# A change to a kernel

A Trainium2 kernel in raw Bass. Each change is traced through the code before it is run; then its result is given, and at the end why.

## The inputs

The reference program's inputs, by name, type and shape:

~~~text
r_dense_features: float32 [2048, 128]
ids: int32 [2048, 26]
tbl_0: float32 [1250, 128]
tbl_1: float32 [12500, 128]
tbl_2: float32 [1250, 128]
tbl_3: float32 [1250, 128]
tbl_4: float32 [125000, 128]
tbl_5: float32 [1250, 128]
tbl_6: float32 [1000, 128]
tbl_7: float32 [1000, 128]
tbl_8: float32 [1250, 128]
tbl_9: float32 [1000, 128]
tbl_10: float32 [12500, 128]
tbl_11: float32 [12500, 128]
tbl_12: float32 [1000, 128]
tbl_13: float32 [1250, 128]
tbl_14: float32 [1000, 128]
tbl_15: float32 [1000, 128]
tbl_16: float32 [1250, 128]
tbl_17: float32 [1000, 128]
tbl_18: float32 [1000, 128]
tbl_19: float32 [1250, 128]
tbl_20: float32 [1000, 128]
tbl_21: float32 [1000, 128]
tbl_22: float32 [12500, 128]
tbl_23: float32 [1250, 128]
tbl_24: float32 [12500, 128]
tbl_25: float32 [12500, 128]
W_top1: float32 [479, 512]
b_top1: float32 [512]
W_top2: float32 [512, 256]
b_top2: float32 [256]
W_top3: float32 [256, 1]
~~~

## The kernel

This version passes the check below. Parts that the changes do not touch are left out, as marked.

~~~python
import concourse.bass as bass
from concourse import mybir
from contextlib import ExitStack
BATCH = 2048
DIM = 128
TABLE_ROWS = [1250, 12500, 1250, 1250, 125000, 1250, 1000, 1000, 1250, 1000, 12500, 12500, 1000,
              1250, 1000, 1000, 1250, 1000, 1000, 1250, 1000, 1000, 12500, 1250, 12500, 12500]
N_TABLES = len(TABLE_ROWS)
FEATURES = N_TABLES + 1
HIDDEN1 = 512
HIDDEN2 = 256
TILE = 128
N_TILES = BATCH // TILE
SLOTS = 2
GROUPS = N_TILES // SLOTS
GCOLS = SLOTS * TILE
LAST = GROUPS - 1
N_ONEHOT = 10
ONEHOTS = [N_ONEHOT] * GROUPS
SMALL = min(TABLE_ROWS)
ONEHOT_TABLES = [f for f in range(N_TABLES) if TABLE_ROWS[f] == SMALL][:N_ONEHOT]
TABLE_ORDER = [f for f in range(N_TABLES) if f not in ONEHOT_TABLES] + ONEHOT_TABLES
N_RESIDENT = min(ONEHOTS)
GATHERED_TABLES = TABLE_ORDER[:N_TABLES - N_RESIDENT]
N_GATHERED = len(GATHERED_TABLES)
SPLIT = 1 + N_TABLES - N_ONEHOT
OH_ROWS = 8
OH_PARTS = SMALL // OH_ROWS
ONEHOT_BUFS = 3
AHEAD = 2
SHARED = ONEHOT_BUFS - 1
LATE_TABLES = 2
N_SPLIT = N_ONEHOT - LATE_TABLES
LOAD_PARTS = 112
PER_BANK = 512 // TILE
BATCHES = [[min(PER_BANK, N_TABLES - x - i) for i in range(0, N_TABLES - x, PER_BANK)] for x in ONEHOTS]
BATCH_SIZES = [size for q in range(GROUPS) for b in range(SLOTS) for size in BATCHES[q]]
EMB_SLOTS = 6
PACK = 4
GMM = TILE // PACK
CHUNK = 8
CHUNKS = GMM // CHUNK
PAIR_G = FEATURES - 1
HALVES = 2
PER_HALF = PACK // HALVES
ROWS = 128 // HALVES
GRAM_M = PER_HALF * PAIR_G
LAST_ROWS = 128 // PACK
GRAM_ROWS = (HALVES - 1) * ROWS + GRAM_M
PER_PAIR = 2
ONEHOTS_AT = [sum(ONEHOTS[:q]) for q in range(GROUPS + 1)]
COPIES_AT = [sum(-(-x // 2) for x in ONEHOTS[:q]) for q in range(GROUPS + 1)]
BATCHES_AT = [SLOTS * sum(len(sizes) for sizes in BATCHES[:q]) for q in range(GROUPS + 1)]
BLOCK = 3
PAIR_KT = 3
BLOCKS = [(0, 0, 0), (12, 0, 78), (24, 0, 120),
          (3, 1, 0), (15, 1, 69), (18, 1, 102),
          (6, 2, 0), (9, 2, 60), (21, 2, 111)]
KT_BLOCKS = [[m for m in BLOCKS if m[1] == kt] for kt in range(PAIR_KT)]
BLOCKS.sort()
KT_ROWS = [127, 126, 126, 128]
BIAS_ROW = 126
KT1 = PAIR_KT + 1
M1 = HIDDEN1 // 128
M2 = HIDDEN2 // 128
N_MOVES = len(BLOCKS)
def block_size(f):
    return min(BLOCK, PAIR_G - f), PAIR_G - f
def pair_row(f, g):
    place = [0] + [t + 1 for t in TABLE_ORDER]
    i, j = sorted((place[f], place[g + 1]))
    return i * (2 * FEATURES - i - 1) // 2 + j - i - 1
def first_table(q):
    return N_ONEHOT - ONEHOTS[q]
def table_of(q, i):
    return (N_SPLIT + i) % N_ONEHOT if q == 0 else first_table(q) + i
def onehot_place(q, i):
    return i % ONEHOT_BUFS if i % ONEHOT_BUFS == SHARED else (i % ONEHOT_BUFS + q) % SHARED
def place_free(q, i):
    if i >= ONEHOT_BUFS:
        return ONEHOTS_AT[q] + i - ONEHOT_BUFS + 1
    if q == 0:
        return 0
    return ONEHOTS_AT[q - 1] + 1 + max(k for k in range(ONEHOTS[q - 1]) if onehot_place(q - 1, k) == onehot_place(q, i))
def early_onehots(q):
    return 1 if q == 2 else 2
def batch_at(q, b, i=0):
    return BATCHES_AT[q] + b * len(BATCHES[q]) + i
def batch_slot(n):
    slot = n % EMB_SLOTS
    return slot, sum(BATCH_SIZES[k] for k in range(slot, n + 1, EMB_SLOTS))
def bank_uses(bank, n):
    return len(range(bank, n, 2))
def batches_after(q, i):
    n = len(BATCHES[q])
    return [k for k in range(n) if max(0, ONEHOTS[q] - 1 - n + k) == i]
def build(nc, dense_t, ids, ids_t, tables, w1, w2, b2, w3, scratch, out):
# ... lines 98 to 100 left out
    ALU = mybir.AluOpType
    ACT = mybir.ActivationFunctionType
# ... lines 103 to 105 left out
    with ctx:
        def sb(name, shape, dt=fp32):
            return ctx.enter_context(nc.sbuf_tensor(name, shape, dt))
        def pb(name, shape):
            return ctx.enter_context(nc.psum_tensor(name, shape, fp32))
        def sem(name):
            return ctx.enter_context(nc.semaphore(name))
        def over(name, shape):
            with nc.sbuf_tensor(name + "_raw", shape, fp32) as raw:
                pass
            return raw, sb(name + "_low", shape, fp32r)
        def under(name, shape):
            return ctx2.enter_context(nc.sbuf_tensor(name, shape, fp32))
# ... lines 119 to 130 left out
        x1 = sb("x1", [128, KT1, GCOLS])
        with nc.sbuf_tensor("ids_cast", [N_ONEHOT, GCOLS], fp32r) as ids_cast:
            pass
        x1_high = sb("x1_high", [128, KT1, GCOLS], fp32r)
        x1_low = sb("x1_low", [128, KT1, GCOLS], fp32r)
# ... lines 136 to 148 left out
        with ExitStack() as ctx3:
            h1_high = ctx3.enter_context(nc.sbuf_tensor("h1_high", [128, M1, GCOLS], fp32r))
            h1_low = ctx3.enter_context(nc.sbuf_tensor("h1_low", [128, M1, GCOLS], fp32r))
        onehot_shared = sb("onehot_shared", [128, OH_ROWS, GCOLS], fp32r)
        onehots = [onehot_own[:, k, :, :] for k in range(SHARED)] + [onehot_shared[:, :, :]]
        ps_t = [pb(f"ps_t{i}", [128, PER_BANK * TILE]) for i in range(2)]
        ps_p = [pb(f"ps_p{i}", [128, PER_PAIR * GCOLS]) for i in range(2)]
        gram_banks = pb("gram_banks", [128, 2, CHUNK, 512 // CHUNK])
        ps_g = [gram_banks[:, i, :, :] for i in range(2)]
        ps_m = [pb(f"ps_m{i}", [128, 512]) for i in range(2)]
        ps_y = ps_m[1][:, 0:SLOTS]
        ps_rows = ps_m[0][:, 512 - OH_ROWS:]
        ids_loaded = sem("ids_loaded")
        first_ids_loaded = sem("first_ids_loaded")
# ... lines 163 to 167 left out
        dense_low = sem("dense_low")
# ... lines 169 to 176 left out
        table_loaded = [sem(f"table_loaded{i}") for i in range(N_ONEHOT)]
        table_high_made = sem("table_high_made")
        table_low_made = sem("table_low_made")
        table_in_bank = [sem(f"table_in_bank{h}") for h in range(2)]
        weights_loaded = [sem(f"weights_loaded{i}") for i in range(2)]
        late_high_made = sem("late_high_made")
        late_low_made = sem("late_low_made")
        onehot_made = sem("onehot_made")
        onehot_used = sem("onehot_used")
        products_copied = sem("products_copied")
        transposed = sem("transposed")
        bank_copied = [sem(f"bank_copied{i}") for i in range(2)]
        gram_made = sem("gram_made")
        gram_copied = sem("gram_copied")
        last_gram_copied = [sem(f"last_gram_copied{i}") for i in range(2)]
        gram_stored = [sem(f"gram_stored{b}") for b in range(SLOTS)]
        x1_packed = sem("x1_packed")
        x1_high_made = sem("x1_high_made")
        x1_low_made = sem("x1_low_made")
        h1_made = sem("h1_made")
        h1_high_made = sem("h1_high_made")
        h1_low_made = sem("h1_low_made")
        h2_made = sem("h2_made")
        h2_copied = sem("h2_copied")
        h2_scaled = sem("h2_scaled")
        h2_summed = sem("h2_summed")
        y_made = sem("y_made")
        y_copied = sem("y_copied")
        last_x1_packed = [[sem(f"last_x1_packed{b}_{kt}") for kt in range(PAIR_KT)] for b in range(SLOTS)]
        last_x1_pool = [sem(f"last_x1_pool{kt}") for kt in range(PAIR_KT)]
        last_x1_high = sem("last_x1_high")
        last_x1_low = sem("last_x1_low")
        last_h1_made = sem("last_h1_made")
        last_h1_high = sem("last_h1_high")
        last_h1_low = sem("last_h1_low")
        last_h2_made = sem("last_h2_made")
        last_h2_copied = [sem(f"last_h2_copied{m}") for m in range(M2)]
        out_stored = sem("out_stored")
        def features(f, n, b=None):
            pairs = TILE // PER_HALF
            m = slice(0, SLOTS * pairs) if b is None else slice(b * pairs, (b + 1) * pairs)
            return featT[:, m, f:f + n, :].rearrange("d m f i -> d f m i")
        def onehot_rows(q, i, n):
            at = i % PER_PAIR * GCOLS
            return ps_p[(COPIES_AT[q] + i // PER_PAIR) % 2][:, at:at + n * GCOLS]
        def transposed_batch(q, b, i):
            n = batch_at(q, b, i)
            k = BATCH_SIZES[n]
            src = ps_t[n % 2][:, 0:k * TILE]
            return features(1 + i * PER_BANK, k, b), src.rearrange("d (f m i) -> d f m i", f=k, i=PER_HALF)
        def tile_cols(b):
            return slice(b * TILE, (b + 1) * TILE)
        def gram_copy(b, c):
            n = b * CHUNKS + c
            src = ps_g[n % 2][0:GRAM_ROWS, :, 0:GRAM_M].rearrange("p k (g i) -> p i g k", i=PER_HALF)
            return gram[:, b, :, :, c * CHUNK:(c + 1) * CHUNK], src
        def last_gram_copy(c, s):
            at = s * GMM + c * CHUNK
            src = ps_g[c % 2][s * LAST_ROWS:s * LAST_ROWS + PAIR_G, :, 0:PAIR_G]
            return last_gram[:, :, at:at + CHUNK], src.rearrange("f k g -> f g k")
        def stored_block(q, b, j):
            at = b * TILE + j * GMM
            first, i = j // PER_HALF * ROWS, j % PER_HALF
            return scratch[q % 2, :, :, at:at + GMM], gram[first + i:first + GRAM_M:PER_HALF, b, i, :, :]
        def packed_block(q, cols, f, kt, row):
            n, g = block_size(f)
            return x1[row:row + n * g, kt, cols], scratch[q % 2, f:f + n, f:PAIR_G, cols]
        def last_block(f, kt, row):
            n, g = block_size(f)
            return x1[row:row + n * g, kt, tile_cols(1)], last_gram[f:f + n, f:PAIR_G, :]
        def h_bank(m):
            return ps_m[m % 2][:, 0:GCOLS]
        last_h1_banks = [ps[:, 0:GCOLS] for ps in ps_t + ps_m]
        last_h2_banks = [ps_p[m][:, 0:GCOLS] for m in range(M2)]
        last_y_banks = [ps_g[b][:, 0, 0:2] for b in range(SLOTS)]
        last_y = gram_banks[:, :, 0, 0:2].rearrange("p b u -> p u b")
        table_banks = [ps_g[h][0:OH_PARTS, :, :].rearrange("p k n -> p (k n)") for h in range(2)]
        table_halves = [slice(h * PER_BANK * TILE, (h + 1) * PER_BANK * TILE) for h in range(2)]
        weights = [(w1.rearrange("(k p) n -> p k n", p=128), w1_raw, w1_high, w1_low),
                   (w2.rearrange("(k p) n -> p k n", p=128), w2_raw, w2_high, w2_low)]
        WEIGHT_PARTS = [(0, k, k + 1) for k in range(KT1)] + [(1, k, k + 2) for k in range(0, M1, 2)]
        WEIGHTS_AFTER, WEIGHTS_AHEAD = [3, 5, 7, 9], [3, 5, 8, 9]
        N_LATE = 2 * LATE_TABLES + len(WEIGHT_PARTS)
        def late_table(n):
            table, part = N_SPLIT + n // 2, table_halves[n % 2]
            return (ps_m[1][0:OH_PARTS, :], table_raw[:, table, part], table_high[:, table, part],
                    table_low[:, table, part])
        def late_weights(n):
            w, first, last = WEIGHT_PARTS[n]
            _, raw, high, low = weights[w]
            k = slice(first, last)
            return (ps_m[1][:, :].rearrange("p (k n) -> p k n", k=last - first), raw[:, k, :], high[:, k, :],
                    low[:, k, :])
        def group_ids(q, first, last):
            src = ids_t[q:q + 1, first * GCOLS:last * GCOLS].to_broadcast([128, (last - first) * GCOLS])
            return ids_by_table[:, first:last, :].rearrange("p i s -> p (i s)"), src
        block = ctx.enter_context(nc.Block())
        @block.sync
        def _(sp):
            def load_ids(q, part):
                first, last = ((0, ONEHOT_BUFS), (ONEHOT_BUFS, ONEHOTS[q]))[part]
                at = first_table(q)
                sp.dma_start(*group_ids(q, at + first, at + last)).then_inc(group_ids_loaded[part], 16)
            sp.dma_start(ids_all[:, :, :].rearrange("p t f -> p (t f)"), ids_v).then_inc(ids_loaded, 16)
            for i in range(N_ONEHOT):
                table = table_of(0, i)
                src = tables[ONEHOT_TABLES[table]].rearrange("(p k) d -> p (k d)", k=OH_ROWS)
                for p in (slice(0, LOAD_PARTS), slice(LOAD_PARTS, OH_PARTS)):
                    sp.dma_start(table_raw[p, table, :], src[p, :]).then_inc(table_loaded[table], 16)
            sp.wait_ge(ids_casted, 1)
            load_ids(1, 0)
            for n, (src, raw, _, _) in enumerate(weights):
                sp.dma_start(raw[:, :, :], src).then_inc(weights_loaded[n], 16)
            load_ids(1, 1)
            def store_gram(q, b):
                sp.wait_ge(gram_copied, CHUNKS * (SLOTS * q + b + 1))
                if q > 1:
                    sp.wait_ge(x1_packed, 16 * N_MOVES * (q - 1))
                for j in range(PACK):
                    sp.dma_start(*stored_block(q, b, j)).then_inc(gram_stored[b], 16)
            def pack_x1(q):
                if q > 0:
                    sp.wait_ge(x1_high_made, q)
                    sp.wait_ge(x1_low_made, q)
                for b in range(SLOTS):
                    sp.wait_ge(gram_stored[b], 16 * PACK * (q + 1))
                for move in BLOCKS:
                    sp.dma_start(*packed_block(q, slice(0, GCOLS), *move)).then_inc(x1_packed, 16)
            def load_dense(q):
                sp.wait_ge(dense_copied, q)
                sp.wait_ge(dense_high, q)
                sp.wait_ge(dense_low, q)
                sp.dma_start(x1[:, PAIR_KT, :], dense_t[:, q * GCOLS:(q + 1) * GCOLS]).then_inc(dense_loaded, 16)
            for q in range(LAST):
                if q > 0:
                    sp.wait_ge(onehot_made, ONEHOTS_AT[q] + ONEHOT_BUFS)
                    load_ids(q + 1, 0)
                    sp.wait_ge(onehot_made, ONEHOTS_AT[q + 1])
                    load_ids(q + 1, 1)
                store_gram(q, 0)
# ... lines 317 to 319 left out
            store_gram(LAST, 0)
            sp.wait_ge(x1_high_made, LAST)
            sp.wait_ge(x1_low_made, LAST)
            sp.wait_ge(gram_stored[0], 16 * PACK * GROUPS)
            for kt in range(PAIR_KT - 1):
# ... lines 325 to 334 left out
        def _(pool):
# ... lines 336 to 342 left out
            for t in range(N_TILES):
                q, b = t // SLOTS, t % SLOTS
                for i, size in enumerate(BATCHES[q]):
# ... lines 346 to 349 left out
                    for k in range(size):
# ... lines 351 to 354 left out
                        ).then_inc(gathered[slot], 16)
            pool.wait_ge(x1_high_made, LAST)
            pool.wait_ge(x1_low_made, LAST)
            pool.wait_ge(gram_stored[0], 16 * PACK * GROUPS)
            for move in KT_BLOCKS[PAIR_KT - 1]:
                pool.dma_start(*packed_block(LAST, tile_cols(0), *move)).then_inc(last_x1_packed[0][PAIR_KT - 1], 16)
            pool.wait_ge(last_gram_copied[0], CHUNKS)
            pool.wait_ge(last_gram_copied[1], CHUNKS)
# ... lines 363 to 365 left out
        def _(pe):
            def spread_ids(i):
                table = table_of(0, i)
                nc.tensor.matmul(ps_m[i % 2][:, 0:GCOLS], ident_r[:, table:table + 1].to_broadcast([N_ONEHOT, 128]),
                                 ids_cast[:, :], start=True, stop=True).then_inc(ids_spread, 1)
            def onehot_product(q, i):
# ... lines 372 to 383 left out
                if q == 1 and table >= N_SPLIT:
                    pe.wait_ge(late_low_made, 2 * (table - N_SPLIT + 1))
                pe.wait_ge(onehot_made, n + 1)
                for k in range(OH_ROWS):
                    dims = slice(k * DIM, (k + 1) * DIM)
# ... lines 389 to 397 left out
                if q == 0 and i + 3 < ONEHOTS[0]:
                    pe.wait_ge(onehot_made, n + 2)
                    spread_ids(i + 3)
            def transpose_batch(q, b, i):
                n = batch_at(q, b, i)
                slot, count = batch_slot(n)
                pe.wait_ge(gathered[slot], 16 * count)
                if n >= 2:
                    pe.wait_ge(bank_copied[n % 2], bank_uses(n % 2, n))
                for k in range(BATCH_SIZES[n]):
                    last = nc.tensor.transpose(ps_t[n % 2][:, k * TILE:(k + 1) * TILE], emb[:, slot, k, :], ident[:, :])
                last.then_inc(transposed, 1)
            def products_and_transposes(q, first=0):
                for i in range(first, ONEHOTS[q]):
                    onehot_product(q, i)
                    for k in batches_after(q, i):
                        transpose_batch(q, 0, k)
            def features_ready(q, b):
                for bank in range(2):
                    pe.wait_ge(bank_copied[bank], bank_uses(bank, batch_at(q, b + 1)))
                if b == 0:
                    pe.wait_ge(dense_copied, q + 1)
                    pe.wait_ge(products_copied, COPIES_AT[q + 1])
            def keep_busy(n):
                for _ in range(n):
                    nc.tensor.matmul(ps_p[1][:, 0:128], ident[:, :], ident[:, :], start=True, stop=True)
            def gram_products(buffer, first):
                for k in range(CHUNK):
                    for h in range(HALVES):
                        m, rows = (first + k) * HALVES + h, slice(h * ROWS, h * ROWS + GRAM_M)
                        last = nc.tensor.matmul(ps_g[buffer][rows, k, 0:GRAM_M],
                                                featT[:, m, 0:PAIR_G, :].rearrange("d f i -> d (f i)"),
                                                featT[:, m, 1:FEATURES, :], start=True, stop=True)
                return last
            def last_gram_products(c):
                for k in range(CHUNK):
                    for j in range(PACK):
                        m, i = (GMM + c * CHUNK + k) * HALVES + j // PER_HALF, j % PER_HALF
                        rows = slice(j * LAST_ROWS, j * LAST_ROWS + PAIR_G)
                        last = nc.tensor.matmul(ps_g[c % 2][rows, k, 0:PAIR_G], featT[:, m, 0:PAIR_G, i],
                                                featT[:, m, 1:FEATURES, i], start=True, stop=True)
                return last
            def gram_chunk(q, b, c):
                n = (SLOTS * q + b) * CHUNKS + c
                if n >= 2:
                    pe.wait_ge(gram_copied, n - 1)
                gram_products(n % 2, b * GMM + c * CHUNK).then_inc(gram_made, 1)
            def last_gram_chunk(c):
                if c >= 2:
                    pe.wait_ge(last_gram_copied[0], c - 1)
                    pe.wait_ge(last_gram_copied[1], c - 1)
                else:
                    pe.wait_ge(gram_copied, SLOTS * CHUNKS * LAST + CHUNKS + c - 1)
                last_gram_products(c).then_inc(gram_made, 1)
            def split_products(out, w_high, w_low, x_high, x_low, first, final):
                nc.tensor.matmul(out, w_high, x_high, start=first, stop=False)
                nc.tensor.matmul(out, w_high, x_low, start=False, stop=False)
                return nc.tensor.matmul(out, w_low, x_high, start=False, stop=final)
            def x1_ready(u):
                pe.wait_ge(x1_high_made, u + 1)
                pe.wait_ge(x1_low_made, u + 1)
                pe.wait_ge(dense_high, u + 1)
                pe.wait_ge(dense_low, u + 1)
                if u == 0:
                    pe.wait_ge(late_low_made, N_LATE)
            def layer1(u, m):
                if m == 1 and u > 0:
                    pe.wait_ge(y_copied, u)
                if m >= 2:
                    pe.wait_ge(h1_low_made, M1 * u + m - 1)
                for kt in range(KT1):
                    n = KT_ROWS[kt]
                    w = slice(m * 128, (m + 1) * 128)
                    last = split_products(h_bank(m), w1_high[0:n, kt, w], w1_low[0:n, kt, w],
                                          x1_high[0:n, kt, :], x1_low[0:n, kt, :], kt == 0, kt == KT1 - 1)
                last.then_inc(h1_made, 1)
            def layer1_and_transposes(q):
                for m in range(M1):
                    layer1(q - 1, m)
                    if m >= M1 - 2:
                        transpose_batch(q, 1, m)
            def layer2(u):
                def products(m, kts):
                    w = slice(m * 128, (m + 1) * 128)
                    for kt in kts:
                        last = split_products(h_bank(m), w2_high[:, kt, w], w2_low[:, kt, w],
                                              h1_high[:, kt, :], h1_low[:, kt, :], kt == 0, kt == M1 - 1)
                    return last
# ... lines 486 to 491 left out
            def layer3(u):
                pe.wait_ge(h2_summed, u + 1)
                for b in range(SLOTS):
                    last = nc.tensor.matmul(ps_y[:, b:b + 1], h2_sum[:, tile_cols(b)], ones[:, :], start=True, stop=True)
                last.then_inc(y_made, 1)
            def last_layer1(kt):
                n = KT_ROWS[kt]
                for m in range(M1):
                    if kt == PAIR_KT and m >= 2:
                        pe.wait_ge(h2_copied, M2 * (LAST - 1) + m - 1)
                    w = slice(m * 128, (m + 1) * 128)
                    last = split_products(last_h1_banks[m], w1_high[0:n, kt, w], w1_low[0:n, kt, w],
                                          x1_high[0:n, kt, :], x1_low[0:n, kt, :], kt == PAIR_KT, kt == PAIR_KT - 1)
                    if kt == PAIR_KT - 1:
                        last.then_inc(last_h1_made, 1)
            def last_layer2():
                for kt in range(M1):
                    pe.wait_ge(last_h1_high, kt + 1)
                    pe.wait_ge(last_h1_low, kt + 1)
                    for m in range(M2):
                        w = slice(m * 128, (m + 1) * 128)
                        last = split_products(last_h2_banks[m], w2_high[:, kt, w], w2_low[:, kt, w],
                                              h1_high[:, kt, :], h1_low[:, kt, :], kt == 0, kt == M1 - 1)
                        if kt == M1 - 1:
                            last.then_inc(last_h2_made, 1)
            def last_layer3(kt):
                for b in range(SLOTS):
                    last = nc.tensor.matmul(last_y_banks[b][:, 1:2], h2[:, kt, tile_cols(b)], w3_sb[:, kt:kt + 1],
                                            start=(kt == 0), stop=(kt == M2 - 1))
                return last
            def first_tile(q):
                products_and_transposes(q, AHEAD if q == 1 else 0)
                if q > 1:
                    layer3(q - 2)
                transpose_batch(q, 1, 0)
                features_ready(q, 0)
                for c in range(CHUNKS):
                    gram_chunk(q, 0, c)
                transpose_batch(q, 1, 1)
            pe.wait_ge(ids_casted, 1)
            pe.wait_ge(setup_done, 3)
            for i in range(2):
                spread_ids(i)
            pe.wait_ge(ident_ready, 2)
            keep_busy(6)
            pe.wait_ge(onehot_made, 1)
            spread_ids(2)
            first_tile(0)
            transpose_batch(0, 1, 2)
            onehot_product(1, 0)
            transpose_batch(0, 1, 3)
            for i in range(1, AHEAD):
# ... lines 544 to 563 left out
            pe.wait_ge(dense_low, GROUPS)
            last_layer1(PAIR_KT)
            for kt in range(PAIR_KT):
                pe.wait_ge(last_x1_high, 1 + kt + 1)
                pe.wait_ge(last_x1_low, 1 + kt + 1)
# ... lines 569 to 579 left out
            last.then_inc(y_made, 1)
        @block.vector
        def _(dve):
            def make_onehot(q, i):
                if q == 0:
                    dve.wait_ge(ids_spread, i + 1)
                    ids_at, rows_at = ps_m[i % 2][:, 0:GCOLS], row_id[:, :]
                else:
                    dve.wait_ge(group_ids_loaded[0 if i < ONEHOT_BUFS else 1], 16 * q)
                    dve.wait_ge(rows_placed, 1)
                    ids_at, rows_at = ids_by_table[:, table_of(q, i), :], ps_rows
                if place_free(q, i) > 0:
                    dve.wait_ge(onehot_used, place_free(q, i))
                if early_onehots(q) <= i < ONEHOT_BUFS and q > 1:
                    dve.wait_ge(h2_copied, M2 * (q - 2) + 1)
                    dve.wait_ge(h2_made, M2 * (q - 1))
                shape = [128, OH_ROWS, GCOLS]
                nc.vector.tensor_tensor(
                    onehots[onehot_place(q, i)], ids_at.unsqueeze(1).to_broadcast(shape),
                    rows_at.unsqueeze(2).to_broadcast(shape), ALU.is_equal).then_inc(onehot_made, 1)
            def make_onehots(q, first, last):
                for i in range(first, last):
                    make_onehot(q, i)
            def copy_transposes(q, i):
                n = batch_at(q, 1, i)
                dve.wait_ge(transposed, n + 1)
                nc.vector.tensor_copy(*transposed_batch(q, 1, i)).then_inc(bank_copied[n % 2], 1)
            def copy_last_gram(c):
                dve.wait_ge(gram_made, SLOTS * CHUNKS * LAST + CHUNKS + c + 1)
                for s in range(PACK // 2, PACK):
                    last = nc.vector.tensor_copy(*last_gram_copy(c, s))
                last.then_inc(last_gram_copied[1], 1)
            def split_x1(q):
                dve.wait_ge(x1_high_made, q + 1)
                at = slice(0, 128), slice(0, PAIR_KT)
                nc.vector.tensor_sub(x1_low[at], x1[at], x1_high[at].bitcast(fp32)).then_inc(x1_low_made, 1)
            def split_dense(q):
                dve.wait_ge(dense_high, q + 1)
                nc.vector.tensor_sub(x1_low[:, PAIR_KT, :], x1[:, PAIR_KT, :],
                                     x1_high[:, PAIR_KT, :].bitcast(fp32)).then_inc(dense_low, 1)
            def split_h1(u, m):
                dve.wait_ge(h1_high_made, M1 * u + m + 1)
                nc.vector.scalar_tensor_tensor(
                    h1_low[:, m, :], h_bank(m), 0.0, h1_high[:, m, :].bitcast(fp32),
                    op0=ALU.max, op1=ALU.subtract).then_inc(h1_low_made, 1)
            def split_last_x1(n, cols, kts):
                dve.wait_ge(last_x1_high, n + 1)
                nc.vector.tensor_sub(x1_low[:, kts, cols], x1[:, kts, cols],
                                     x1_high[:, kts, cols].bitcast(fp32)).then_inc(last_x1_low, 1)
            def sum_h2(u):
                dve.wait_ge(h2_scaled, u + 1)
                dve.wait_ge(y_made, u)
                nc.vector.scalar_tensor_tensor(h2_sum[:, :], h2[:, 1, :], w3_sb[:, 1:2], h2_part[:, :],
                                               op0=ALU.mult, op1=ALU.add).then_inc(h2_summed, 1)
            def split_late_table(n):
                dve.wait_ge(late_high_made, n + 1)
                bank, _, high, low = late_table(n)
                nc.vector.tensor_sub(low, bank, high.bitcast(fp32)).then_inc(late_low_made, 1)
            def split_weights(n):
                dve.wait_ge(late_high_made, 2 * LATE_TABLES + n + 1)
                bank, _, high, low = late_weights(n)
                nc.vector.tensor_sub(low, bank, high.bitcast(fp32)).then_inc(late_low_made, 1)
            def split_table(i):
                for h, part in enumerate(table_halves):
                    dve.wait_ge(table_in_bank[h], i + 1)
                    nc.vector.tensor_sub(table_low[:, i, part], table_banks[h],
                                         table_high[:, i, part].bitcast(fp32)).then_inc(table_low_made, 1)
            dve.wait_ge(row_ids_made, 1)
            nc.vector.tensor_copy(row_id[:, :], row_id_int[:, :]).then_inc(row_ids_cast, 1)
            nc.vector.memset(x1[96:128, 0:PAIR_KT, :], 1.0).then_inc(setup_done, 1)
            nc.vector.memset(ones[:, :], 1.0).then_inc(setup_done, 1)
            dve.wait_ge(ident_ready, 2)
            nc.vector.tensor_copy(ident_r[:, :], ident[0:N_ONEHOT, 0:N_ONEHOT]).then_inc(setup_done, 1)
            dve.wait_ge(first_ids_loaded, 16)
            nc.vector.tensor_copy(ids_cast[:, :], ids_by_table[0:N_ONEHOT, 0, :]).then_inc(ids_casted, 1)
            dve.wait_ge(row_ids_cast, 1)
            make_onehots(0, 0, ONEHOT_BUFS + 1)
            for i in range(N_SPLIT):
                split_table(i)
                if ONEHOT_BUFS + 1 + i < N_ONEHOT:
                    make_onehot(0, ONEHOT_BUFS + 1 + i)
            nc.vector.tensor_copy(ps_rows, row_id_int[:, :]).then_inc(rows_placed, 1)
            make_onehot(1, 0)
            split_late_table(0)
            make_onehot(1, 1)
            copy_transposes(0, 0)
            split_late_table(1)
            copy_transposes(0, 1)
            copy_transposes(0, 2)
            split_late_table(2)
            split_late_table(3)
            copy_transposes(0, 3)
            make_onehot(1, 2)
            split_dense(0)
            split_weights(0)
            for q in range(1, GROUPS):
                for i in range(ONEHOT_BUFS, ONEHOTS[q]):
                    make_onehot(q, i)
                    if q == 1 and i in WEIGHTS_AFTER:
                        split_weights(1 + WEIGHTS_AFTER.index(i))
                if q < LAST:
                    make_onehot(q + 1, 0)
                if q == 1:
                    split_weights(len(WEIGHT_PARTS) - 1)
                elif q < LAST:
                    make_onehot(q + 1, 1)
                copy_transposes(q, 0)
                split_x1(q - 1)
                copy_transposes(q, 1)
                if q == LAST:
                    continue
                for m in range(M1):
                    split_h1(q - 1, m)
                    if m >= M1 - 2:
                        copy_transposes(q, m)
                split_dense(q)
                make_onehots(q + 1, early_onehots(q + 1), ONEHOT_BUFS)
                sum_h2(q - 1)
            for m in range(M1):
                split_h1(LAST - 1, m)
                if m >= M1 - 2:
                    copy_transposes(LAST, m)
            split_dense(LAST)
            dve.wait_ge(onehot_used, ONEHOTS_AT[GROUPS])
            for c in range(CHUNKS):
                copy_last_gram(c)
            dve.wait_ge(vectors_loaded, 32)
            for m in range(M2):
                dve.wait_ge(h2_made, M2 * (LAST - 1) + m + 1)
                nc.vector.tensor_scalar(h2[:, m, :], h_bank(m), b2_sb[:, m:m + 1], 0.0, op0=ALU.add, op1=ALU.max)\
                    .then_inc(h2_copied, 1)
            dve.wait_ge(h2_copied, M2 * LAST)
            nc.vector.tensor_scalar(h2_part[:, :], h2[:, 0, :], w3_sb[:, 0:1], None, op0=ALU.mult)\
                .then_inc(h2_scaled, 1)
            sum_h2(LAST - 1)
            split_last_x1(0, tile_cols(0), slice(0, PAIR_KT))
            for kt in range(PAIR_KT):
                split_last_x1(1 + kt, tile_cols(1), slice(kt, kt + 1))
            for m in range(M1):
                dve.wait_ge(last_h1_high, m + 1)
                nc.vector.scalar_tensor_tensor(
                    h1_low[:, m, :], last_h1_banks[m], 0.0, h1_high[:, m, :].bitcast(fp32),
                    op0=ALU.max, op1=ALU.subtract).then_inc(last_h1_low, 1)
            dve.wait_ge(y_made, LAST)
            dve.wait_ge(last_h2_made, 2)
            nc.vector.tensor_scalar(h2[:, 1, :], last_h2_banks[1], b2_sb[:, 1:2], 0.0, op0=ALU.add, op1=ALU.max)\
                .then_inc(last_h2_copied[1], 1)
        @block.scalar
        def _(act):
            act.dma_start(ids_by_table[0:N_ONEHOT, 0, :], ids_t[0:1, :].rearrange("o (i s) -> (o i) s", i=N_ONEHOT))\
                .then_inc(first_ids_loaded, 16)
            act.dma_start(x1[:, PAIR_KT, :], dense_t[:, 0:GCOLS]).then_inc(dense_loaded, 16)
            with nc.allow_non_contiguous_dma(reason="512 values, once"):
                act.dma_start(b2_sb[:, :], b2.rearrange("(m p) -> p m", p=128)).then_inc(vectors_loaded, 16)
                act.dma_start(w3_sb[:, :], w3.rearrange("(m p) o -> p (m o)", p=128)).then_inc(vectors_loaded, 16)
            def split_table(i):
                act.wait_ge(table_loaded[i], 32)
                nc.scalar.activation(table_high[:, i, :], table_raw[:, i, :], ACT.Copy)\
                    .then_inc(table_high_made, 1)
                for h, part in enumerate(table_halves):
                    if i > 0:
                        act.wait_ge(table_low_made, 2 * (i - 1) + h + 1)
                    nc.scalar.activation(table_banks[h], table_raw[:, i, part], ACT.Copy)\
                        .then_inc(table_in_bank[h], 1)
            def copy_products(q, j):
                n = min(2, ONEHOTS[q] - 2 * j)
                act.wait_ge(onehot_used, ONEHOTS_AT[q] + 2 * j + n)
                nc.scalar.activation(
                    features(SPLIT + table_of(q, 2 * j), n),
                    onehot_rows(q, 2 * j, n).rearrange("d (f m i) -> d f m i", f=n, i=PER_HALF),
                    ACT.Copy).then_inc(products_copied, 1)
            def copy_transposes(q, i):
                n = batch_at(q, 0, i)
                act.wait_ge(transposed, n + 1)
                nc.scalar.activation(*transposed_batch(q, 0, i), ACT.Copy).then_inc(bank_copied[n % 2], 1)
            def split_late(n, bank, raw, high, _):
                if n == 0:
                    act.wait_ge(onehot_made, ONEHOTS[0])
                else:
                    act.wait_ge(late_low_made, n)
                nc.scalar.activation(bank, raw, ACT.Copy)
                nc.scalar.activation(high, raw, ACT.Copy).then_inc(late_high_made, 1)
            def split_late_table(n):
                act.wait_ge(onehot_used, n // 2 + 1)
                split_late(n, *late_table(n))
            def split_weights(n):
                act.wait_ge(weights_loaded[WEIGHT_PARTS[n][0]], 16)
                split_late(2 * LATE_TABLES + n, *late_weights(n))
            def copy_first_half(q):
                act.wait_ge(dense_loaded, 16 * (q + 1))
                for h in range(HALVES):
                    src = x1[:, PAIR_KT, :].rearrange("d (b h i k) -> d b h i k", b=SLOTS, h=HALVES, i=PER_HALF)
                    last = nc.scalar.activation(
                        featT[:, h::HALVES, 0, :].rearrange("d (b k) i -> d b k i", b=SLOTS),
                        src[:, :, h, :, :].rearrange("d b i k -> d b k i"), ACT.Copy)
                last.then_inc(dense_copied, 1)
                for i in range(ONEHOTS[q]):
                    if q == 0 and i < N_SPLIT:
                        split_table(i)
                    if i % 2 == 1 or i == ONEHOTS[q] - 1:
                        copy_products(q, i // 2)
                    for k in batches_after(q, i):
                        copy_transposes(q, k)
                    if q == 0 and i == N_SPLIT - 1:
                        split_late_table(0)
                    if q == 1 and i in WEIGHTS_AHEAD:
                        split_weights(2 + WEIGHTS_AHEAD.index(i))
                if q == 0:
                    split_late_table(1)
            def copy_gram(q, b, c):
                act.wait_ge(gram_made, CHUNKS * (SLOTS * q + b) + c + 1)
                if c == 0 and q > 0:
                    act.wait_ge(gram_stored[b], 16 * PACK * q)
                dst, src = gram_copy(b, c)
                nc.scalar.activation(dst, src, ACT.Copy).then_inc(gram_copied, 1)
            def copy_last_gram(c):
                act.wait_ge(gram_made, SLOTS * CHUNKS * LAST + CHUNKS + c + 1)
                for s in range(PACK // 2):
                    last = nc.scalar.activation(*last_gram_copy(c, s), ACT.Copy)
                last.then_inc(last_gram_copied[0], 1)
            def split_x1(q):
                act.wait_ge(x1_packed, 16 * N_MOVES * (q + 1))
                at = slice(0, 128), slice(0, PAIR_KT)
                nc.scalar.activation(x1_high[at], x1[at], ACT.Copy).then_inc(x1_high_made, 1)
            def split_dense():
                nc.scalar.activation(x1_high[:, PAIR_KT, :], x1[:, PAIR_KT, :], ACT.Copy).then_inc(dense_high, 1)
            def split_last_x1(b, cols, kts):
                for kt in kts:
                    if b == 0:
                        act.wait_ge(last_x1_packed[0][kt], 16 * len(KT_BLOCKS[kt]))
                    else:
                        act.wait_ge(last_x1_packed[1][kt], 16 * (len(KT_BLOCKS[kt]) - 1))
                        act.wait_ge(last_x1_pool[kt], 16)
                at = slice(0, 128), slice(kts[0], kts[-1] + 1), cols
                nc.scalar.activation(x1_high[at], x1[at], ACT.Copy).then_inc(last_x1_high, 1)
            def relu1(u, blocks=range(M1)):
                for m in blocks:
                    act.wait_ge(h1_made, M1 * u + m + 1)
                    nc.scalar.activation(h1_high[:, m, :], h_bank(m), ACT.Relu).then_inc(h1_high_made, 1)
            def relu2(u):
                act.wait_ge(h2_summed, u)
                for m in range(M2):
                    act.wait_ge(h2_made, M2 * u + m + 1)
                    nc.scalar.activation(h2[:, m, :], h_bank(m), ACT.Relu, bias=b2_sb[:, m:m + 1])\
                        .then_inc(h2_copied, 1)
                act.wait_ge(h2_copied, M2 * (u + 1))
                nc.scalar.activation(h2_part[:, :], h2[:, 0, :], ACT.Copy, scale=w3_sb[:, 0:1]).then_inc(h2_scaled, 1)
            def copy_scores(u):
                act.wait_ge(y_made, u + 1)
                nc.scalar.activation(y[:, SLOTS * u:SLOTS * (u + 1)], ps_y, ACT.Copy).then_inc(y_copied, 1)
            for q in range(GROUPS):
                copy_first_half(q)
                if q > 1:
                    copy_scores(q - 2)
                for c in range(CHUNKS):
                    if q > 0 and c == 2:
                        split_x1(q - 1)
                    copy_gram(q, 0, c)
                if q == 0:
                    split_late_table(2)
                    split_dense()
                    split_late_table(3)
                    split_weights(0)
                else:
                    relu1(q - 1)
                    split_dense()
                    if q == 1:
                        act.wait_ge(vectors_loaded, 32)
                if q == LAST:
                    continue
                if q > 0:
                    relu2(q - 1)
                for c in range(CHUNKS):
                    copy_gram(q, 1, c)
                if q == 0:
                    split_weights(1)
            act.wait_ge(onehot_used, ONEHOTS_AT[GROUPS])
            for c in range(CHUNKS):
                copy_last_gram(c)
            act.wait_ge(x1_low_made, LAST)
            act.wait_ge(last_gram_copied[0], CHUNKS)
            act.wait_ge(last_gram_copied[1], CHUNKS)
            act.dma_start(*last_block(*KT_BLOCKS[1][2])).then_inc(last_x1_packed[1][1], 16)
            act.dma_start(*last_block(*KT_BLOCKS[2][1])).then_inc(last_x1_packed[1][2], 16)
            split_last_x1(0, tile_cols(0), range(PAIR_KT))
            for kt in range(PAIR_KT):
                split_last_x1(1, tile_cols(1), range(kt, kt + 1))
            act.wait_ge(h2_made, M2 * LAST)
# ... lines 868 to 874 left out
            act.wait_ge(y_made, GROUPS)
            nc.scalar.activation(y[:, SLOTS * (LAST - 1):].rearrange("p (u b) -> p u b", u=2), last_y, ACT.Copy)\
                .then_inc(y_copied, 1)
def w1_rows(a, b1, np):
    rows = np.zeros((KT1, 128, HIDDEN1), a.dtype)
    for f0, kt, row in BLOCKS:
        n, g = block_size(f0)
        for f in range(f0, f0 + n):
            for k in range(f, PAIR_G):
                rows[kt, row + (f - f0) * g + k - f0] = a[pair_row(f, k)]
    rows[0, BIAS_ROW] = b1
    rows[PAIR_KT] = a[FEATURES * (FEATURES - 1) // 2:]
    return rows.reshape(KT1 * 128, HIDDEN1)
def kernel(**inputs):
# ... lines 889 to 902 left out
    for name in names:
# ... lines 904 to 910 left out
        args[name] = nc.dram_tensor(f"in_{name}_dram", a.shape, _mybir.dt.from_np(a.dtype), kind="ExternalInput").ap()
    out = nc.dram_tensor("out_0_dram", (BATCH, 1), _mybir.dt.float32, kind="ExternalOutput").ap()
    scratch = nc.dram_tensor("gram_dram", (2, PAIR_G, PAIR_G, GCOLS), _mybir.dt.float32, kind="Internal").ap()
# ... lines 914 to 918 left out
~~~

## The check

Each version is built for the chip and then run in the instruction-level simulator with its race detector on. The run must end, and the outputs must be finite and agree with the reference within bounds. A version can fail by a data race, a semaphore race, a deadlock, NaN or inf, wrong values, a read of memory that it has not written, or a refusal by the build. The simulator fills memory that was never written with NaN and refuses most reads of bytes that still belong to an earlier tile.

## Change 1, to the kernel above

~~~diff
--- before.py
+++ after.py
@@ -28,6 +28,7 @@
 OH_PARTS = SMALL // OH_ROWS
 ONEHOT_BUFS = 3
 AHEAD = 2
+PAIRS_AFTER = 5
 SHARED = ONEHOT_BUFS - 1
 LATE_TABLES = 2
 N_SPLIT = N_ONEHOT - LATE_TABLES
@@ -192,6 +193,8 @@
         gram_stored = [sem(f"gram_stored{b}") for b in range(SLOTS)]
         x1_packed = sem("x1_packed")
         x1_high_made = sem("x1_high_made")
+        pairs_in_bank = sem("pairs_in_bank")
+        pairs_left = sem("pairs_left")
         x1_low_made = sem("x1_low_made")
         h1_made = sem("h1_made")
         h1_high_made = sem("h1_high_made")
@@ -244,6 +247,10 @@
         def last_block(f, kt, row):
             n, g = block_size(f)
             return x1[row:row + n * g, kt, tile_cols(1)], last_gram[f:f + n, f:PAIR_G, :]
+        def pairs_part(part):
+            k = (slice(0, 2), slice(2, PAIR_KT))[part]
+            bank = ps_m[1][:, 0:(k.stop - k.start) * GCOLS].rearrange("p (k n) -> p k n", n=GCOLS)
+            return bank, x1[:, k, :], x1_high[:, k, :], x1_low[:, k, :]
         def h_bank(m):
             return ps_m[m % 2][:, 0:GCOLS]
         last_h1_banks = [ps[:, 0:GCOLS] for ps in ps_t + ps_m]
@@ -458,6 +465,8 @@
                 pe.wait_ge(x1_low_made, u + 1)
                 pe.wait_ge(dense_high, u + 1)
                 pe.wait_ge(dense_low, u + 1)
+                if u + 1 < LAST:
+                    pe.wait_ge(onehot_made, ONEHOTS_AT[u + 2] + early_onehots(u + 2))
                 if u == 0:
                     pe.wait_ge(late_low_made, N_LATE)
             def layer1(u, m):
@@ -522,6 +531,7 @@
             def first_tile(q):
                 products_and_transposes(q, AHEAD if q == 1 else 0)
                 if q > 1:
+                    pe.wait_ge(x1_low_made, q)
                     layer3(q - 2)
                 transpose_batch(q, 1, 0)
                 features_ready(q, 0)
@@ -613,6 +623,11 @@
                 dve.wait_ge(x1_high_made, q + 1)
                 at = slice(0, 128), slice(0, PAIR_KT)
                 nc.vector.tensor_sub(x1_low[at], x1[at], x1_high[at].bitcast(fp32)).then_inc(x1_low_made, 1)
+            def split_pairs(u, part):
+                dve.wait_ge(x1_high_made, u + 1)
+                dve.wait_ge(pairs_in_bank, 2 * (u - 1) + part + 1)
+                bank, _, high, low = pairs_part(part)
+                nc.vector.tensor_sub(low, bank, high.bitcast(fp32)).then_inc((pairs_left, x1_low_made)[part], 1)
             def split_dense(q):
                 dve.wait_ge(dense_high, q + 1)
                 nc.vector.tensor_sub(x1_low[:, PAIR_KT, :], x1[:, PAIR_KT, :],
@@ -677,6 +692,8 @@
                     make_onehot(q, i)
                     if q == 1 and i in WEIGHTS_AFTER:
                         split_weights(1 + WEIGHTS_AFTER.index(i))
+                    if q > 1 and i >= ONEHOTS[q] - 2:
+                        split_pairs(q - 1, i - ONEHOTS[q] + 2)
                 if q < LAST:
                     make_onehot(q + 1, 0)
                 if q == 1:
@@ -684,7 +701,8 @@
                 elif q < LAST:
                     make_onehot(q + 1, 1)
                 copy_transposes(q, 0)
-                split_x1(q - 1)
+                if q == 1:
+                    split_x1(0)
                 copy_transposes(q, 1)
                 if q == LAST:
                     continue
@@ -782,6 +800,11 @@
                         copy_transposes(q, k)
                     if q == 0 and i == N_SPLIT - 1:
                         split_late_table(0)
+                    if q > 1 and i == PAIRS_AFTER:
+                        split_x1(q - 1)
+                        put_pairs(q - 1, 0)
+                    if q > 1 and i == ONEHOTS[q] - 2:
+                        put_pairs(q - 1, 1)
                     if q == 1 and i in WEIGHTS_AHEAD:
                         split_weights(2 + WEIGHTS_AHEAD.index(i))
                 if q == 0:
@@ -801,6 +824,11 @@
                 act.wait_ge(x1_packed, 16 * N_MOVES * (q + 1))
                 at = slice(0, 128), slice(0, PAIR_KT)
                 nc.scalar.activation(x1_high[at], x1[at], ACT.Copy).then_inc(x1_high_made, 1)
+            def put_pairs(u, part):
+                if part == 1:
+                    act.wait_ge(pairs_left, u)
+                bank, raw, _, _ = pairs_part(part)
+                nc.scalar.activation(bank, raw, ACT.Copy).then_inc(pairs_in_bank, 1)
             def split_dense():
                 nc.scalar.activation(x1_high[:, PAIR_KT, :], x1[:, PAIR_KT, :], ACT.Copy).then_inc(dense_high, 1)
             def split_last_x1(b, cols, kts):
@@ -832,8 +860,8 @@
                 if q > 1:
                     copy_scores(q - 2)
                 for c in range(CHUNKS):
-                    if q > 0 and c == 2:
-                        split_x1(q - 1)
+                    if q == 1 and c == 2:
+                        split_x1(0)
                     copy_gram(q, 0, c)
                 if q == 0:
                     split_late_table(2)
~~~

### Trace

1. Hunks in order.
 - `PAIRS_AFTER = 5`: a constant.
 - Two semaphores, `pairs_in_bank` and `pairs_left`.
 - `pairs_part(part)`: all of `ps_m[1]` as [128, 2, 256], or its first 256 columns, with slices of `x1`, `x1_high` and `x1_low`.
 - `x1_ready`: an added PE wait on `onehot_made`.
 - `first_tile`: an added PE wait on `x1_low_made` before `layer3`.
 - `split_pairs` (DVE): bank minus high into `x1_low`.
 - DVE loop: for q > 1, `split_pairs` runs after one-hots 8 and 9; the old `split_x1(q - 1)` stays for q = 1 only.
 - `copy_first_half` (ACT): `split_x1` and part 0 at i = 5, part 1 at i = 8.
 - `put_pairs` (ACT): copies `x1` into `ps_m[1]`.
 - ACT loop: the c == 2 `split_x1` is kept for q = 1 only.

2. Shapes and operands. Part 0 has 2·256 = 512 fp32, exactly one 2 KiB bank; part 1 has 256. ACT writes fp32 to PSUM. The DVE subtraction has one PSUM input and one SBUF input, within the limit of one PSUM tensor that the Trainium skill's PSUM page sets for VectorE. Both inputs and the output are [128, k, 256] and start at partition 0. No SBUF is added. Rows 126 and 127 of `x1` are covered by `memset(x1[96:128, 0:PAIR_KT, :], 1.0)`, and the others by the packed blocks. Nothing unwritten is read.

3. Counts. GROUPS = 8, LAST = 7, and every group has 10 one-hots.
 - `x1_low_made`: `split_x1(0)` gives 1, then `split_pairs(q - 1, 1)` for q = 2..7 gives 2..7. This meets the final waits for LAST = 7.
 - `pairs_left`: q = 2 gives 1 and q = 7 gives 6; `wait_ge(pairs_left, u)` with u = 1..6 agrees.
 - `pairs_in_bank`: u = 1 waits for 1 and 2, u = 4 for 7 and 8, u = 6 for 11 and 12. ACT increments in the same order.
 - `x1_high_made`: 1 at q = 1, then q at i = 5. The values match `u + 1`.
 Each of these semaphores has one incrementing engine. Part 1 cannot be put before `pairs_left`, so no wait can be met by the wrong increment.

4. Does ACT hang at i = 5? `split_x1(q - 1)` waits for `x1_packed` ≥ 144·q. By then ACT has issued every `copy_gram(q - 1, 1, c)`, so the PE's Gram products of q − 1 have run. `pack_x1(q - 1)` needs `gram_stored` of q − 1 and both x1 counts at q − 1, which belong to the previous group. The SP loop reaches the store after `onehot_made` ≥ ONEHOTS_AT[q], meaning the one-hots of group q − 1. The calls in lines 317 to 319 are left out. The dense load for q, whatever its place, has already been met by the `dense_loaded` wait at the top of `copy_first_half(q)`. None of the printed waits in this chain needs group q's later work, so no cycle appears.

5. Does the ACT and DVE handshake close? Take q = 2, u = 1. `batches_after` gives transposes after i = 5, 6, 7, 8.
 - ACT at i = 5 needs products 4 and 5 and transpose batch 0. One-hot 5 needs `place_free` = 20 + 3, so DVE is not waiting on this put.
 - DVE makes one-hot 8 once 26 are used, then waits for `x1_high_made` ≥ 2 and `pairs_in_bank` ≥ 1, both given at i = 5.
 - ACT at i = 8 first has copied products 6 and 7 and then batch 3, which the PE transposes after product 8. One-hot 8 is made before DVE's wait. Product 8 falls in the `ps_p` bank of pair 2, which ACT copied at i = 5 before `split_x1`. Part of `onehot_product` is left out, but that is the bank its operand names.
 - ACT then waits for `pairs_left` ≥ 1, incremented by `split_pairs(1, 0)`, which needs only the i = 5 work.
 - DVE makes one-hot 9 (27 used) and takes part 1 once `pairs_in_bank` is 2.
 Every wait points backwards. For q = 7 the indices i = 8 and 9 lie in the same loop, ahead of `if q == LAST: continue`, so that trip also closes.

6. Can the new `layer3` wait hang? `pe.wait_ge(x1_low_made, q)` stands after all ten products of q. Part 1 needs one-hot 9 and batch 3, both earlier on the PE. Nothing in step 5 needs `layer3(q - 2)` or a later transpose. `copy_scores(q - 2)` comes after `copy_first_half(q)`, so ACT does not wait for y before putting part 1.

7. Is `ps_m[1]` free at put 0? Its last users are `layer1(q - 2)` m = 1 and 3, and `layer2(q - 2)` m = 1. In iteration q − 1, ACT's `relu2(q - 2)` waits for both `h2_made` values and then for `h2_copied` ≥ 2(q − 1), so its bank read has finished. DVE's `split_h1` of block 3 read that bank: does a wait order it? Part of `layer2` is left out. On printed lines, `split_h1(q - 2, 3)` comes before `make_onehots(q, ..)` in DVE iteration q − 1 and before `make_onehot(q, 3)`. PE product 3 waits for that one-hot, and ACT's `copy_products(q, 1)` at i = 3 waits for product 3. VectorE is a strict FIFO, so the read precedes put 0 at i = 5. The late-weight uses end before `layer1(0)` through `late_low_made` ≥ N_LATE.

8. Is the bank protected afterwards? Put 1 follows `pairs_left`, after DVE's part 0 read. The PE's next printed write is `layer3`, behind `x1_low_made` ≥ q, after the part 1 read. `layer1(q - 1, 1)` waits for `y_copied` ≥ q − 1, that is `copy_scores(q - 2)`. So PE, ACT and DVE take turns, as the PSUM bank collision rule requires.

9. `ps_m[0]` holds `ps_rows`, which DVE reads in every later one-hot, while `layer1` m = 0 writes that bank. Previously `x1_low_made` came after `make_onehot(q + 1, 0)` and, for q > 1, `(q + 1, 1)`. It now comes before them. Is that collision open? `x1_ready(u)` adds `onehot_made` ≥ ONEHOTS_AT[u + 2] + early. For u = 0 this is 20 + 1, and q = 1 makes only `(2, 0)` early. For u = 1 it is 30 + 2, for u = 5 it is 70 + 2. For u = 6 there is no group 8, and `x1_low_made` = 7 already follows one-hot (7, 9). The gap closes. One-hot `(q + 1, 2)` still waits for `h2_made`. No cycle follows either: those one-hots were already made before the signal that the PE used to await.

10. Buffers `x1`, `x1_high` and `x1_low`. Put 1 reads `x1[:, 2]` before `pairs_in_bank`, DVE's part 1 follows, and then `x1_low_made` releases `pack_x1(q)`, Pool and the tail. Raw reads thus precede the overwrite, though DVE no longer reads `x1` for these groups. ACT overwrites `x1_high` after `relu1(q - 2)` saw `h1_made`, hence after `layer1(q - 2)` read it; the DVE write of `x1_low` follows `x1_high_made`. Part 0's low write is signalled by `pairs_left`, which ACT awaits before the put that enables `x1_low_made`, so the PE's read is ordered after both parts.

11. Values. The ACT Copy of fp32 into fp32 PSUM carries the raw x1, and subtracting the same `x1_high` gives the same low half as before. A later `start=True` matmul overwrites the parked data, and ACT and DVE writes do not alter the bits.

12. Weighing. No fault was found on the printed lines. The riskiest access is ACT's parking of x1 in `ps_m[1]` between `layer2(q - 2)` and `layer3(q - 2)`. It is closed by `pe.wait_ge(x1_low_made, q)` after it and by `relu2`'s `h2_made` waits before it. The `ps_m[0]` exposure is closed by the new `onehot_made` wait. The forecast is a pass, with the remaining risk in the unseen lines of the PE loop.

Verdict before the run: it passes the check (chance of passing: 88 in 100).

### Result

The version passed the check. It also gave the right result on a Trainium2 chip.

## Why change 1 passed

A near version failed with a data race:

~~~text
PsumBankConflict: PSUM bank conflict (core 0): PE WRITE(ps_m0) and the earlier DVE READ(ps_m0) both use PSUM bank 6, partitions 0-31, and nothing orders them: the earlier instruction is DVE instruction #82 and engine PE is only synchronized with DVE instructions through #80.
Prior Instruction I-5095 : DVE TensorTensor wait:S[onehot_used]>=30 out=[dt.float32r@onehot_own_set:[[4096, 128], [1, 2048]]] in=[dt.int32@ids_by_table_set+256:[[2560, 128], [0, 8], [1, 256]], dt.float32@ps_m0_set+504:[[512, 128], [1, 8], [0, 256]]] op=AluOpType.is_equal  update:S[onehot_made]++1
[cut]
~~~

From that version to this one:

~~~diff
--- before.py
+++ after.py
@@ -466,4 +466,6 @@
                 pe.wait_ge(dense_high, u + 1)
                 pe.wait_ge(dense_low, u + 1)
+                if u + 1 < LAST:
+                    pe.wait_ge(onehot_made, ONEHOTS_AT[u + 2] + early_onehots(u + 2))
                 if u == 0:
                     pe.wait_ge(late_low_made, N_LATE)
~~~

The easiest place to break was bank `ps_m[0]`. `ps_rows` lies in its last 8 columns, and every one-hot of group 1 onward reads it as `rows_at`, while `layer1` with m = 0 writes the same bank through `h_bank`.

The change moves the `x1_low_made` signal given in DVE iteration q, for 1 < q < LAST, ahead of `make_onehot(q + 1, 0)` and `make_onehot(q + 1, 1)`. Before, `split_x1(q - 1)` stood after both, so the PE wait on `x1_low_made` also covered those reads. The added line in `x1_ready`, `pe.wait_ge(onehot_made, ONEHOTS_AT[u + 2] + early_onehots(u + 2))`, restores that order.

The near version lacks only this line and the `if` above it. Its message names a DVE read of `ps_m0_set+504` with `onehot_used` >= 30 and `ids_by_table_set+256`. That fits `make_onehot(3, 1)`: `place_free(3, 1)` is 20 + 1 + 9 = 30, and table 1 starts at 256. PE was synchronized only through #80, likely `split_pairs(1, 1)`, against a read at #82; the write is likely `layer1(1, 0)`. For u = 1 the new wait is 30 + 2 = 32, which includes (3, 1).

The deciding rule comes from the message: two engines used one PSUM bank and partitions with nothing ordering them. The Trainium skill's PSUM page says the same per bank and quadrant, whatever the columns.

The trace in hindsight. The forecast was right. Step 9 decided it: it found the moved signal and the added wait, with correct counts of 21, 32 and 72.

Step 2 is false in "the others by the packed blocks": in kt 0 the blocks end at row 123 (120 + 2·2 − 1), so rows 124 and 125 rest on the memset too. Step 10 is false in "DVE no longer reads `x1` for these groups": `split_dense(q)` still reads `x1[:, PAIR_KT, :]`. Step 9 is too broad in "It now comes before them": for q = 1, `split_x1(0)` still follows `make_onehot(2, 0)`. None of these changes the finding.

Steps 4, 5 and 7 leaned on left-out lines, and step 9 on an unprinted call of `x1_ready`. The pass settles, for the simulator, the doubts over a hang and over `ps_m[1]`; the separate chip run gave the right result.

To carry over. When a signal is moved earlier on an engine, list the accesses that used to precede it and check that the waiting engine is still ordered after each one, including small constants kept in the same PSUM bank.
